# A change to a kernel

A Trainium2 kernel in raw Bass. Each change is traced through the code before it is run; then its result is given, and at the end why.

## The inputs

From the reference program:

~~~python
kernel_name = 'mk_adaln_ffn_d1_seqx_r2_bef02c'
_drawn_inputs = setup_inputs
def setup_inputs(seed: int=0):
    np.random.seed(seed)
    _w = jnp.asarray
    def _rec_inputs():
        import jax
        import jax.numpy as jnp
        _rk = jax.random.key(seed)
        x = -0.000125 + 0.9999 * jax.random.normal(jax.random.fold_in(_rk, 1), (8, 512, 2048), jnp.float32)
        _lenS = 512 - jax.random.randint(jax.random.fold_in(_rk, 7), (8,), 0, max(1, 512 // 4) + 1, jnp.int32)
        _lenS2 = 512 - jax.random.randint(jax.random.fold_in(_rk, 8), (8,), 0, max(1, 512 // 4) + 1, jnp.int32)
        itok_B_3_7 = jax.random.randint(jax.random.fold_in(_rk, 11), (8,), 3, 8, jnp.int32)
        return (x, itok_B_3_7)
    x, itok_B_3_7 = _rec_inputs()
    def _L0_cond_setup():
        import jax, jax.numpy as jnp
        import numpy as np
        RANK = 16
        ALPHA = 16.0
        SCALING = ALPHA / RANK
        N_ADAPTERS = 8
        IN_F = 2048
        OUT_F = 2048
        BATCH = 4
        SEQ = 1024
        key = jax.random.key(seed)
        kx, ka, kb, ki = jax.random.split(key, 4)
        x = jax.random.normal(kx, (BATCH, SEQ, IN_F), dtype=jnp.float32)
        A = jax.random.normal(ka, (N_ADAPTERS, OUT_F, RANK), dtype=jnp.float32) * 0.02
        B = jax.random.normal(kb, (N_ADAPTERS, RANK, IN_F), dtype=jnp.float32) * 0.02
        adapter_ids = jax.random.randint(ki, (BATCH,), 0, N_ADAPTERS, dtype=jnp.int32)
        return {'x': x, 'A': A, 'B': B, 'adapter_ids': adapter_ids}
    _L0_cond_all = _L0_cond_setup()
    _L0_cond_in = {k: v for k, v in _L0_cond_all.items() if k in ('A', 'B')}
    del _L0_cond_all
    def _L0_ffn_setup():
        import jax, jax.numpy as jnp
        import numpy as np
        TOP_K = 2
        SCALING = 32.0 / 64.0
        key = jax.random.key(seed)
        ks = jax.random.split(key, 6)
        Bsz, S, Din, Dout, R, E = (4, 1024, 2048, 2048, 64, 16)
        x = jax.random.normal(ks[0], (Bsz, S, Din), dtype=jnp.float32)
        base_w = jax.random.normal(ks[1], (Dout, Din), dtype=jnp.float32) * 0.02
        base_b = jax.random.normal(ks[2], (Dout,), dtype=jnp.float32) * 0.02
        A = jax.random.normal(ks[3], (R, Din), dtype=jnp.float32) * (1.0 / np.sqrt(Din))
        B = jax.random.normal(ks[4], (E, Dout, R), dtype=jnp.float32) * 0.02
        router_w = jax.random.normal(ks[5], (E, Din), dtype=jnp.float32) * 0.02
        return {'x': x, 'base_w': base_w, 'base_b': base_b, 'A': A, 'B': B, 'router_w': router_w}
    _L0_ffn_all = _L0_ffn_setup()
    _L0_ffn_in = {k: v for k, v in _L0_ffn_all.items() if k in ('base_w', 'base_b', 'A', 'B', 'router_w')}
    del _L0_ffn_all
    return {'x': x, 'itok_B_3_7': itok_B_3_7, 'L0_cond_A': _L0_cond_in['A'], 'L0_cond_B': _L0_cond_in['B'], 'L0_ffn_base_w': _L0_ffn_in['base_w'], 'L0_ffn_base_b': _L0_ffn_in['base_b'], 'L0_ffn_A': _L0_ffn_in['A'], 'L0_ffn_B': _L0_ffn_in['B'], 'L0_ffn_router_w': _L0_ffn_in['router_w']}
def setup_inputs(seed=0):
    import zlib
    import numpy as np
    out = dict(_drawn_inputs(seed))
    spreads = {}
    factors = {'L0_ffn_base_b': 2.768, 'L0_ffn_A': 8.0, 'L0_ffn_B': 8.0, 'L0_ffn_router_w': 8.0}
    for name, (base, spread) in spreads.items():
        noise = np.random.default_rng([zlib.crc32(name.encode()), seed]).standard_normal(out[name].shape)
        drawn = base * np.exp(spread * noise) if base else spread * noise
        out[name] = jnp.asarray(drawn.astype(out[name].dtype))
    for name, factor in factors.items():
        out[name] = (out[name] * factor).astype(out[name].dtype)
    return out
~~~

## The kernel

This version passes the check below. Parts that the changes do not touch are left out, as marked.

~~~python
from contextlib import ExitStack
import concourse.bass as bass
from concourse import mybir
F32 = mybir.dt.float32
F32R = mybir.dt.float32r
I32 = mybir.dt.int32
U32 = mybir.dt.uint32
ALU = mybir.AluOpType
ACT = mybir.ActivationFunctionType
AX = mybir.AxisListType
P = 128
BANK = 512
RING = 8
XRING = 8
def adaln_ffn(nc, x, itok, cond_A, cond_B, base_w, base_b, ffn_A, ffn_B, router_w, out):
    NB, T, D = x.shape
    NAD, _, RK = cond_A.shape
    E, O, R = ffn_B.shape
    NT = T // P
    NC = D // BANK
    KD = D // P
    KC = KD // NC
    OC = O // BANK
    EH = E // 2
    NP = E // 2
    MT = OC * NT
    assert T == BANK and NB * RK == P and NAD * RK == P and 2 * R == P and EH * RK == P and D == O
    W_GROUPS = O // (NT * P)
    PIECES = 2 * W_GROUPS
    NW = PIECES * KD
    TB_R, TB = 2 * RK, 3 * RK
    SQ = 32
    RS = (R + E + SQ - 1) // SQ
    NQ = P // SQ
    XD = D // NQ // 2
    BK = 2 * RK
    ET = BANK // P
    EG = 4
    GROUPS = E // EG * OC
    PER_C = E // EG
    WB = 4
    WN = BANK // 2
    x_v = x.rearrange("b (t p) d -> b p t d", p=P)
    out_v = out.rearrange("b (t p) d -> b p t d", p=P)
    w_q = base_w.rearrange("(g t l) (q d) -> g q l t d", t=WN // SQ, l=SQ, q=NQ)
    bexp_v = ffn_B.rearrange("(i a q) (c p t) r -> c q i p a (t r)", q=2, a=EG, c=OC, t=ET)
    condb_v = cond_B.rearrange("n k d -> (n k) d").rearrange("(t l) (q d) -> q l t d", l=SQ, q=NQ)
    ffna_v = ffn_A.rearrange("(t l) (q d) -> q l t d", l=SQ, q=NQ)
    x_0 = x[0].rearrange("(t l) (q d) -> q l t d", l=SQ, q=NQ)
    x_q = x.rearrange("b (t l) (q g d) -> b g q l t d", l=SQ, q=NQ, g=2)
    condA_q = cond_A.rearrange("n (q a l r) k -> n q l a (r k)", q=NQ, l=SQ, r=2)
    with ExitStack() as ctx:
        def sb(name, shape, dt=F32):
            return ctx.enter_context(nc.sbuf_tensor(name, shape, dt))
        def sem(name):
            return ctx.enter_context(nc.semaphore(name))
        def f32(ap):
            return ap.bitcast(F32)
        g_dram = nc.dram_tensor("g_hilo", (2, P, O), F32, kind="Internal").ap()
        xbuf = [sb(f"xbuf{q}", [P, NT, D]) for q in range(2)]
        xres = xbuf[1]
        xquad = xbuf[0][:, :, :].rearrange("p t d -> p (t d)").rearrange("p (g t d) -> p g t d", g=2, d=XD)
        bexpT = sb("bexpT", [P, OC, NP, BANK])
        with (nc.sbuf_tensor("early", [P, 2, RING, WN], F32) as early,
              nc.sbuf_tensor("early_u", [P, 2, 2, EG, ET * R], F32) as early_u):
            wT = early[:, 0, :, :]
            e_early = [early_u[:, q, l, :, :] for q, l in ((1, 0), (1, 1), (0, 1))]
            a_t = early[:, 1, :, :].rearrange("p l o -> p (l o)").rearrange("p (s m) -> p s m", s=KD)
        h_r = sb("h_r", [P, 2, 2, 2, BANK], F32R)
        u_r = sb("u_r", [P, 2, 2, 2, T], F32R)
        sbx_r = sb("sbx_r", [P, 2, T], F32R)
        gm_r = sb("gm_r", [P, O], F32R)
        xT = sb("xT", [P, XRING, T])
        bT = sb("bT", [P, KD, NB // 2, BK])
        table = sb("table", [P, NB, TB])
        cur = sb("cur", [P, 2, TB])
        tmp = sb("tmp", [P, 2, T])
# ... lines 78 to 80 left out
        spread = sb("spread", [P, 2, P])
        pick = sb("pick", [P, 2, RK])
        mask = sb("mask", [P, 2])
        iota_e = sb("iota_e", [P, E])
        tok = sb("tok", [1, NB], I32)
        mx = sb("mx", [P, NT])
        ex = sb("ex", [P, NT, E])
        ssum = sb("ssum", [P, NT])
        rs = sb("rs", [P, NT])
        top = sb("top", [P, NT, 8])
        sel = xT[:, 0, 0:NT * 2 * E].rearrange("p (t k e) -> p t k e", t=NT, k=2)
        comb = xT[:, 1, 0:NT * E].rearrange("p (t e) -> p t e", t=NT)
        wt2 = xT[:, 1, 128:128 + 2 * NT].rearrange("p (t k) -> p t k", t=NT)
        topf = xT[:, 1, 256:256 + 2 * NT].rearrange("p (t k) -> p t k", t=NT)
        topi = xT[:, 1, 384:384 + 8 * NT].bitcast(U32).rearrange("p (t k) -> p t k", t=NT)
        combk = xT[:, 2:4, :].rearrange("p a (t e k) -> p (a t) e k", e=E, k=RK)
        flat = bexpT[:, :, :, :].rearrange("p c a o -> p (c a o)")
        def carve(at, n):
            return flat[:, at:at + n]
        conda_q = carve(0, D).rearrange("p (n a f) -> p n a f", n=NAD, f=2 * RK)
        condb_q = carve(D, D).rearrange("p (t d) -> p t d", t=P // SQ)
        ffna_q = carve(2 * D, RS * BANK).rearrange("p (t d) -> p t d", t=RS)
        ffnaT = carve(3 * D, KD * RS * SQ).rearrange("p (s m) -> p s m", s=KD)
        xquad0 = carve(4 * D, 4 * D).rearrange("p (t d) -> p t d", d=BANK)
        e_in = e_early + [xT[:, XRING // 2:XRING // 2 + 2, :].rearrange("p a t -> p (a t)")
                          .rearrange("p (a m) -> p a m", a=EG)]
        w_in = [xbuf[b][:, :, :].rearrange("p t d -> p (t d)").rearrange("p (h t d) -> p h t d", h=2, d=BANK)[:, h]
                for b, h in ((1, 0), (1, 1), (0, 0), (0, 1))]
        bias_n = xT[:, XRING // 2:, :].rearrange("p a t -> p (a t)")
        bT_all = xT[:, 0:XRING // 2, :].rearrange("p a t -> p (a t)").rearrange("p (j n k) -> p j n k", n=NAD, k=RK)
        grT = tmp[0:E, :, :].rearrange("e a t -> e (a t)").rearrange("e (b g k) -> e b g k", b=NB, k=RK)
        g_out = [f32(u_r[:, 0, 0, :, :])] * (W_GROUPS - 1) + [tmp[:, :, :]]
        ps = ctx.enter_context(nc.psum_tensor("ps", [P, 8, BANK], F32))
        HB, ACC, MISC, BXB = 2, 4, 6, 7
        s_const, s_idn, s_masks, s_iota = sem("const"), sem("idn"), sem("masks"), sem("iota")
        s_tok, s_conda, s_condb, s_small, s_bias = sem("tok"), sem("conda"), sem("condb"), sem("small"), sem("bias")
        s_load = [[sem(f"w_loaded{k}_half{h}") for k in range(WB)] for h in range(2)]
        s_ein = [sem(f"expert_in{k}") for k in range(4)]
        s_ef, s_ec = sem("experts_flipped"), sem("experts_copied")
        s_store = [sem(f"store{c}") for c in range(OC)]
        s_xres = [sem(f"xres{c}") for c in range(NC)]
        s_x0 = [sem(f"x0_loaded_half{h}") for h in range(2)]
        s_xquad = [sem(f"xquad{g}") for g in range(2)]
        s_gst, s_gm = sem("g_stored"), [sem(f"gm{c}") for c in range(NC)]
        s_biashi, s_biaslo = sem("bias_hi"), sem("bias_lo")
        s_a = sem("a_copied")
        s_wt, s_wmm = sem("w_transposed"), sem("w_used")
        s_ghi, s_glo = sem("g_hi"), sem("g_lo")
        s_fat, s_bT, s_bsel = sem("ffna_transposed"), sem("b_transposed"), sem("b_selected")
        s_sm, s_grs, s_sel, s_table = sem("ga_gr"), sem("gr_copied"), sem("gr_spread"), sem("table_done")
        s_cur = sem("cur")
# ... lines 132 to 137 left out
        s_h, s_hhi, s_hlo = sem("h_done"), sem("h_hi"), sem("h_lo")
        s_acc, s_out = sem("tile_done"), sem("tile_added")
        s_dve, s_gate = sem("dve_chain"), sem("dve_gate")
        DVE_PER_FRONT = 17
        def need(eng, s, v):
            if v > 0:
                eng.wait_ge(s, v)
        class Batch:
            def __init__(self, n):
                self.n, self.half, self.q = n, n // 2, n % 2
        def batches(step):
            for n in range(NB):
                step(Batch(n), Batch(n + 1) if n + 1 < NB else None)
        def is_last(f):
            return f.n + 1 >= NB
        X_AT = {44 + 3 * j: j for j in range(KD)}
        BX_AFTER = {66: 4, 92: 8}
        SLOT_AT = {94: 8, 97: 9, 101: 10, 104: 11, 107: 12, 118: 13, 122: 14}
        SLOT_LAG = 4
        GA_AFTER, SEL_AFTER = 42, 48
        AT_AT, BT_AT, FA_AT, GA_AT, SEL_AT = 6, 24, 40, 46, 54
        H_AFTER = 122
        E_AT = {20: 0, 26: 1, 34: 2, 40: 3, 52: 4, 60: 5, 70: 6, 78: 7, 95: 8, 102: 9, 109: 10, 117: 11}
        E_LATE = {0: 12, 2: 13, 4: 14, 6: 15}
        E_SLOT = (0, 1, 2, 0, 1, 2, 0, 1, 2, 0, 1, 3, 0, 3, 1, 0)
        E_FRESH, EIN_AT = 11, 94
        PIECE_AT, X0_AT = {10: 4, 27: 5, 42: 6, 58: 7}, 26
        GHI_AT, GLO_AT = 34, 38
        XRES_AT, XQ_AT = 96, 110
        EB = 0
        def e_where(g):
            return g // PER_C, g // 2 % 2, g % 2
        def e_users(g):
            return [k for k in range(g) if E_SLOT[k] == E_SLOT[g]]
        def e_next(g):
            return [k for k in range(g + 1, GROUPS) if E_SLOT[k] == E_SLOT[g]][:1]
        def load_experts(eng, g, h):
            c, q, i = e_where(g)
            if e_users(g):
                eng.wait_ge(s_ef, e_users(g)[-1] + 1)
            elif g == E_FRESH:
                eng.wait_ge(s_bxq, KD)
            half = slice(h * (P // 2), (h + 1) * (P // 2))
            eng.dma_start(e_in[E_SLOT[g]][half], bexp_v[c, q, i, half]).then_inc(s_ein[E_SLOT[g]], 16)
        def load_small(eng, qs):
            for q in qs:
                eng.dma_start(ffna_q[q * SQ:(q + 1) * SQ, 0:R // SQ, :], ffna_v[q]).then_inc(s_small, 16)
                eng.dma_start(ffna_q[q * SQ:q * SQ + E, R // SQ, :], router_w[:, q * BANK:(q + 1) * BANK])\
                   .then_inc(s_small, 16)
        def load_cond_b(eng, qs):
            for q in qs:
                eng.dma_start(condb_q[q * SQ:(q + 1) * SQ], condb_v[q]).then_inc(s_condb, 16)
        T_AT = {m: (2 * m, 2 * m + 1) for m in range(8)}
        BX_BEFORE = {4: range(0, 8), 8: range(8, 16)}
        REFILL_AT = {4: 0, 8: 1}
        H_LO_AT = 1
        BXP_AT = 8
        SPREAD_AT, MAX_AT, EXP_AT, TOP_AT, COMB_AT, COMBK_AT = 9, 9, 9, 10, 11, 12
        CT_AT = UP_AT = {13: 0, 14: 1}
        def load_xquad(eng, b, g, qs):
            for q in qs:
                eng.dma_start(xquad[q * SQ:(q + 1) * SQ, g], x_q[b, g, q]).then_inc(s_xquad[g], 16)
        def load_x0(eng, qs):
            for q in qs:
                eng.dma_start(xquad0[q * SQ:(q + 1) * SQ], x_0[q]).then_inc(s_x0[q // 2], 16)
        def load_w(eng, n, qs):
            need(eng, s_wt, (n - WB + 1) * KD)
            for q in qs:
                eng.dma_start(w_in[n % WB][q * SQ:(q + 1) * SQ], w_q[n, q]).then_inc(s_load[q // 2][n % WB], 16)
        def load_xres(eng, b, c):
            eng.dma_start(xres[:, :, c * BANK:(c + 1) * BANK],
                          x_v[b, :, :, c * BANK:(c + 1) * BANK]).then_inc(s_xres[c], 16)
        def xquad_free(eng, f, g):
            eng.wait_ge(s_xe, f.n * KD + (g + 1) * KD // 2)
        def load_cond_a(eng, ns):
            for n in ns:
                for q in range(NQ):
                    eng.dma_start(conda_q[q * SQ:(q + 1) * SQ, n, :, :], condA_q[n, q]).then_inc(s_conda, 16)
        def adapter(eng, b):
            return eng.value_load(tok[0:1, b:b + 1], min_val=0, max_val=NAD - 1)
        block = ctx.enter_context(nc.Block())
        @block.sync
        def _(sp):
            def store_g(g):
                sp.wait_ge(s_glo, g + 1)
                sp.dma_start(g_dram[:, :, g * BANK:(g + 1) * BANK].rearrange("l p o -> p l o"),
                             g_out[g]).then_inc(s_gst, 16)
            def load_gm(b, c):
                for rep in range(2):
                    for l in range(2):
                        row = (2 * rep + l) * RK
                        sp.dma_start(f32(gm_r[row:row + RK, c * BANK:(c + 1) * BANK]),
                                     g_dram[l, b * RK:(b + 1) * RK, c * BANK:(c + 1) * BANK]).then_inc(s_gm[c], 16)
            load_w(sp, 0, (0, 1))
            load_cond_a(sp, range(0, NAD // 2))
            for row in (64, 96):
                sp.dma_start(bias_n[row:row + 1, :], base_b.rearrange("(a o) -> a o", a=1)).then_inc(s_bias, 16)
            load_w(sp, 1, (0, 1))
            load_cond_b(sp, (0, 1))
            load_w(sp, 2, (0, 1))
            sp.wait_ge(s_const, 1)
            load_small(sp, (0, 1))
            load_experts(sp, 0, 0)
            load_w(sp, 3, (0, 1))
            load_experts(sp, 1, 0)
            load_experts(sp, 2, 0)
            load_w(sp, 4, (0, 1))
            load_experts(sp, 3, 0)
            load_experts(sp, 4, 0)
            load_x0(sp, (0, 1))
            load_w(sp, 5, (0, 1))
            load_experts(sp, 5, 0)
            load_experts(sp, 6, 0)
            store_g(0)
            load_w(sp, 6, (0, 1))
            load_experts(sp, 7, 0)
            load_w(sp, 7, (0, 1))
            load_experts(sp, 8, 0)
            load_experts(sp, 9, 0)
            store_g(1)
            load_experts(sp, 10, 0)
            sp.wait_ge(s_gst, 32)
            for c in range(2):
                load_gm(0, c)
            sp.wait_ge(s_wt, 6 * KD)
            for c in range(0, OC, 2):
                load_xres(sp, 0, c)
            load_experts(sp, 11, 0)
            store_g(2)
            load_experts(sp, 12, 0)
            sp.wait_ge(s_wt, 7 * KD)
            load_xquad(sp, 1, 0, (0, 1))
            sp.wait_ge(s_gst, 48)
            load_gm(0, 2)
            load_experts(sp, 13, 0)
            load_experts(sp, 14, 0)
            sp.wait_ge(s_wt, 8 * KD)
            load_xquad(sp, 1, 1, (0, 1))
            store_g(3)
            sp.wait_ge(s_gst, 64)
            load_gm(0, 3)
            load_experts(sp, 15, 0)
            def step(b, f):
                for c in range(OC):
                    if f is None and c == OC - 1:
                        for t in range(NT):
                            sp.wait_ge(s_out, b.n * MT + NT * c + t + 1)
                            sp.dma_start(out_v[b.n, :, t, c * BANK:(c + 1) * BANK],
                                         xres[:, t, c * BANK:(c + 1) * BANK]).then_inc(s_store[c], 16)
                        continue
                    if f is not None and c < 2 and not is_last(f):
                        xquad_free(sp, f, c)
                        load_xquad(sp, f.n + 1, c, range(0, NQ // 2))
                    sp.wait_ge(s_out, b.n * MT + NT * (c + 1))
                    sp.dma_start(out_v[b.n, :, :, c * BANK:(c + 1) * BANK],
                                 xres[:, :, c * BANK:(c + 1) * BANK]).then_inc(s_store[c], 16)
                    if f is None:
                        continue
                    load_gm(f.n, c)
                    if c > 0:
                        reload(b, f, c - 1)
                if f is not None:
                    reload(b, f, OC - 1)
            def reload(b, f, c):
                sp.wait_ge(s_store[c], b.n * 16 + 16)
                load_xres(sp, f.n, c)
            batches(step)
            for c in range(OC):
                sp.wait_ge(s_store[c], 16 * NB + (16 * (NT - 1) if c == OC - 1 else 0))
        @block.gpsimd
        def _(pool):
            pool.memset(ffna_q[:, R // SQ, :], 0.0).then_inc(s_const, 1)
            pool.wait_ge(s_const, 1)
            pool.memset(ident[:, :], 0.0).then_inc(s_idn, 1)
            pool.wait_ge(s_idn, 1)
            pool.affine_select(out=ident[:, :], in_=ident[:, :], compare_op=ALU.not_equal, fill=1.0, base=0,
                               pattern=[[-1, P]], channel_multiplier=1).then_inc(s_idn, 1)
            fills = [(f32(gm_r[64:P, :]), 0.0), (table[:, :, :], 0.0), (f32(sbx_r[64:P, :, :]), 1.0)]
            pool.wait_ge(s_idn, 2)
            for n, (where, value) in enumerate(fills):
                pool.memset(where, value).then_inc(s_const, 1)
                pool.wait_ge(s_const, n + 2)
            pool.iota(iota_e[:, :], [[1, E]], base=0, channel_multiplier=0,
                      allow_small_or_imprecise_dtypes=True).then_inc(s_iota, 1)
            pool.wait_ge(s_iota, 1)
            pool.wait_ge(s_tok, 16)
            ids = [adapter(pool, b) for b in range(NB)]
            pool.wait_ge(s_bias, 32)
            for n, row in enumerate((64, 96)):
                pool.tensor_copy(gm_r[row:row + 1, :], bias_n[row:row + 1, :]).then_inc(s_biashi, 1)
                pool.wait_ge(s_biashi, n + 1)
            pool.tensor_tensor(gm_r[96:97, :], bias_n[96:97, :], f32(gm_r[96:97, :]), ALU.subtract)\
                .then_inc(s_biaslo, 1)
            pool.wait_ge(s_bT, KC)
            pool.wait_ge(s_biaslo, 1)
            for b in range(NB):
                pool.tensor_copy(bT[:, :, b // 2, b % 2 * RK:(b % 2 + 1) * RK],
                                 bT_all[:, :, bass.ds(ids[b], 1), :].rearrange("p j n k -> p j (n k)"))\
                    .then_inc(s_bsel, 1)
            def front(f):
                pool.wait_ge(s_table, 4)
                need(pool, s_h, (f.n - 1) * 2 * OC)
                need(pool, s_lg, f.n - 1)
                pool.tensor_copy(cur[:, f.q, :], table[:, f.n, :]).then_inc(s_cur, 1)
# ... lines 342 to 346 left out
                if f.n == 0:
                    pool.wait_ge(s_ef, E_FRESH)
                for h in range(2):
                    pool.wait_ge(s_uhi, f.n * 2 + h + 1)
                    pool.tensor_tensor(u_r[:, f.q, 1, h, :], tmp[:, h, :], f32(u_r[:, f.q, 0, h, :]),
                                       ALU.subtract).then_inc(s_ulo, 1)
            pool.wait_ge(s_biaslo, 1)
            front(Batch(0))
            def step(b, f):
                if f is not None:
                    front(f)
            batches(step)
        @block.scalar
        def _(act):
            def copy(dst, src):
                return act.activation(dst, src, ACT.Copy)
            act.dma_start(tok[:, :], itok.rearrange("(a b) -> a b", a=1)).then_inc(s_tok, 16)
            load_w(act, 0, (2, 3))
            load_cond_a(act, range(NAD // 2, NAD))
            load_w(act, 1, (2, 3))
            load_cond_b(act, (2, 3))
            load_w(act, 2, (2, 3))
            act.wait_ge(s_const, 1)
            load_small(act, (2, 3))
            load_experts(act, 0, 1)
            load_w(act, 3, (2, 3))
            load_experts(act, 1, 1)
            load_experts(act, 2, 1)
            act.wait_ge(s_idn, 2)
            act.activation(mx[:, 0:1], ident[:, 0:1], ACT.Copy)
            def copy_experts(g):
                act.wait_ge(s_ef, g + 1)
                for k in e_next(g):
                    load_experts(act, k, 1)
                for at, there, count in ((0, s_a, NB), (0, s_bT, KC), (1, s_fat, 2), (1, s_sm, 1),
                                         (2, s_xe, KD)):
                    if g == PER_C * at:
                        act.wait_ge(there, count)
                c, q, i = e_where(g)
                src = ps[:, EB:EB + 2, :].rearrange("p b o -> p (b o)")\
                    .rearrange("p (a h m) -> p a m h", a=EG, h=2)
                dst = bexpT[q * R:(q + 1) * R, c, i * EG:(i + 1) * EG, :].rearrange("r a (m h l) -> r l a m h", h=2, l=2)
                for l in range(2):
                    ins = copy(dst[:, l], src[l * R:(l + 1) * R])
                ins.then_inc(s_ec, 1)
            def g_hi(g):
                act.wait_ge(s_wmm, (g + 1) * 2 * KD)
                need(act, s_gst, 16 * g)
                if g == W_GROUPS - 1:
                    act.wait_ge(s_ulo, 2)
                copy(g_out[g][:, 0, :].bitcast(F32R), ps[:, ACC + g % 2, :]).then_inc(s_ghi, 1)
            def h_hi(b, c):
                for h in range(2):
                    act.wait_ge(s_h, (b.n * OC + c) * 2 + h + 1)
                    if h == 0:
                        need(act, s_acc, (b.n * OC + c - 1) * NT)
                    copy(h_r[:, c % 2, 0, h, :], ps[:, HB + h, :]).then_inc(s_hhi, 1)
            def slot(f, m, refill=True):
                if refill and m in REFILL_AT and not is_last(f):
                    xquad_free(act, f, REFILL_AT[m])
                    load_xquad(act, f.n + 1, REFILL_AT[m], range(NQ // 2, NQ))
                if m == BXP_AT:
                    act.wait_ge(s_bxq, f.n * KD + KD)
# ... lines 410 to 424 left out
                if m == COMBK_AT:
                    act.wait_ge(s_comb, f.n + 1)
                    for a in range(2):
                        copy(combk[:, 2 * a:2 * a + 2].rearrange("p t e k -> p (t e) k"),
                             comb[:, 2 * a:2 * a + 2].rearrange("p t e -> p (t e)").unsqueeze(2)
                             .to_broadcast([P, 2 * E, RK])).then_inc(s_combk, 1)
                if m in UP_AT:
                    h = UP_AT[m]
# ... lines 433 to 437 left out
            for n in range(NW):
                if n in PIECE_AT:
                    load_w(act, PIECE_AT[n], (2, 3))
                if n == X0_AT:
                    load_x0(act, (2, 3))
                if n == EIN_AT:
                    load_experts(act, E_FRESH, 1)
                if n == XRES_AT:
                    act.wait_ge(s_wt, 6 * KD)
                    for c in range(1, OC, 2):
                        load_xres(act, 0, c)
                if n == XQ_AT:
                    act.wait_ge(s_wt, 7 * KD)
                    load_xquad(act, 1, 0, (2, 3))
                if n >= GHI_AT and n % (2 * KD) == GHI_AT % (2 * KD):
                    g_hi(n // (2 * KD) - 1)
                if n in E_AT:
                    copy_experts(E_AT[n])
                if n in SLOT_AT:
                    if SLOT_AT[n] in UP_AT:
                        act.wait_ge(s_gst, 16 * (W_GROUPS - 1))
                    slot(first, SLOT_AT[n], False)
            g_hi(W_GROUPS - 1)
            act.wait_ge(s_wmm, NW)
            h_hi(first, 0)
            act.wait_ge(s_wt, NW)
            load_xquad(act, 1, 1, (2, 3))
            def step(b, f):
                for c in range(OC):
                    for t in range(NT):
                        if t == H_LO_AT:
                            if c < OC - 1:
                                h_hi(b, c + 1)
                            elif f is not None:
                                h_hi(f, 0)
                        if b.n == 0 and c * NT + t in E_LATE:
                            copy_experts(E_LATE[c * NT + t])
                        if f is not None:
                            slot(f, c * NT + t)
            batches(step)
        @block.vector
        def _(dve):
            dve.wait_ge(s_idn, 2)
            dve.tensor_reduce(pick[:, :, :].rearrange("p q k -> p (q k)"),
                              ident[:, :].rearrange("p (g c) -> p c g", c=2 * RK), AX.X, ALU.add)\
               .then_inc(s_masks, 1)
            dve.wait_ge(s_masks, 1)
            dve.tensor_reduce(mask[:, :], pick[:, :, :], AX.X, ALU.add).then_inc(s_masks, 1)
            for q in range(2):
                dve.tensor_copy(spread[:, q, :].rearrange("p (g k) -> p g k", k=RK),
                                pick[:, q, :].unsqueeze(1).to_broadcast([P, P // RK, RK])).then_inc(s_masks, 1)
            dve.wait_ge(s_tok, 16)
            ids = [adapter(dve, b) for b in range(NB)]
            def take_a():
                dve.wait_ge(s_conda, 16 * NAD * NQ)
                for b in range(NB):
                    dve.tensor_copy(a_t[:, :, b * RK:(b + 1) * RK].rearrange("p (a r) k -> p a r k", r=2),
                                    conda_q[:, bass.ds(ids[b], 1), :, :]
                                    .rearrange("p n a (r k) -> p (n a) r k", r=2)).then_inc(s_a, 1)
            def ffna_transposes():
                dve.wait_ge(s_small, 2 * NQ * 16)
                by_r = ffna_q.rearrange("p t (a l r) -> p r a t l", l=SQ, r=2)
                to_r = ffnaT.rearrange("p (a r) (t l) -> p r a t l", r=2, l=SQ)
                for r in range(2):
                    dve.transpose(to_r[:, r], by_r[:, r]).then_inc(s_fat, 1)
            def w_transpose(n):
                g, s = n // KD, n % KD
                if s == 0:
                    for half in range(2):
                        dve.wait_ge(s_load[half][g % WB], (g // WB + 1) * NQ // 2 * 16)
                need(dve, s_wmm, n - RING + 1)
                if n == 0:
                    dve.wait_ge(s_const, 1)
                src = w_in[g % WB].rearrange("p t (a l r) -> p a r t l", l=SQ, r=2)[:, s // 2, s % 2]
                dve.transpose(wT[:, n % RING, :].rearrange("p (t l) -> p t l", l=SQ), src).then_inc(s_wt, 1)
            def b_transposes():
                dve.wait_ge(s_condb, 16 * NQ)
                for i in range(KC):
                    dve.transpose(bT_all[:, 4 * i:4 * i + 4, :, :].rearrange("p j n k -> p j (n k)")
                                  .rearrange("p j (t l) -> p j t l", l=SQ),
                                  condb_q[:, :, i * P:(i + 1) * P].rearrange("p t (j l) -> p j t l", l=SQ))\
                       .then_inc(s_bT, 1)
            def take_ga():
                dve.wait_ge(s_const, 3)
                dve.wait_ge(s_sm, 1)
                ga = ps[:, MISC, 0:P].rearrange("p (b k) -> p b k", b=NB)
                for n in range(2):
                    dve.tensor_scalar(table[n * R:(n + 1) * R, :, n * RK:(n + 1) * RK],
                                      ga[0:R], 0.5, None, ALU.mult).then_inc(s_table, 1)
                dve.tensor_copy(grT, ps[R:R + E, MISC, 0:P].rearrange("p (b k) -> p b k", b=NB).unsqueeze(2)
                                .to_broadcast([E, NB, P // RK, RK])).then_inc(s_grs, 1)
            def take_sel():
                dve.wait_ge(s_sel, 1)
                by_q = ps[:, MISC, P:P + NB * E].rearrange("p (h q e) -> p q h e", q=2, e=E)
                to_q = table[:, :, TB_R:TB_R + E].rearrange("p (h q) e -> p q h e", q=2)
                for q in range(2):
                    dve.tensor_scalar(to_q[:, q], by_q[:, q], mask[:, q:q + 1], None, ALU.mult)\
                       .then_inc(s_table, 1)
            def g_lo(g):
                dve.wait_ge(s_ghi, g + 1)
                dve.tensor_tensor(g_out[g][:, 1, :].bitcast(F32R), ps[:, ACC + g % 2, :], g_out[g][:, 0, :],
                                  ALU.subtract).then_inc(s_glo, 1)
            def h_lo(b, c):
                for h in range(2):
                    dve.wait_ge(s_hhi, (b.n * OC + c) * 2 + h + 1)
                    dve.tensor_tensor(h_r[:, c % 2, 1, h, :], ps[:, HB + h, :], f32(h_r[:, c % 2, 0, h, :]),
                                      ALU.subtract).then_inc(s_hlo, 1)
            def x_transpose(f, j):
                g, i = j // (KD // 2), j % (KD // 2)
                if f.n == 0:
                    src = xquad0[:, :, j * SQ:(j + 1) * SQ]
                    if j == 0:
                        for half in range(2):
                            dve.wait_ge(s_x0[half], NQ // 2 * 16)
                else:
                    src = xquad[:, g, :, i * SQ:(i + 1) * SQ]
                    if i == 0:
                        dve.wait_ge(s_xquad[g], f.n * NQ * 16)
                if j == 0:
                    need(dve, s_ct, f.n * 2)
                if f.n == 1 and j == XRING // 2:
                    dve.wait_ge(s_ef, max(g for g in range(GROUPS) if E_SLOT[g] == E_SLOT[E_FRESH]) + 1)
                need(dve, s_bxq, f.n * KD + j - XRING + 1)
                dve.transpose(xT[:, j % XRING, :].rearrange("p (t l) -> p t l", l=SQ), src).then_inc(s_xe, 1)
            def slot(f, m, x_too=True):
                base = f.n * DVE_PER_FRONT
                at = {MAX_AT: 0, TOP_AT: 1, COMB_AT: 10}.get(m, 0)
                count = [at]
                def link(ins):
                    count[0] += 1
                    return ins.then_inc(s_dve, 1)
                def after(n=None):
                    dve.wait_ge(s_dve, base + (count[0] if n is None else n))
                def wide(ap):
                    return ap.unsqueeze(2).to_broadcast([P, NT, E])
# ... lines 573 to 621 left out
            for n in range(NW):
# ... lines 623 to 631 left out
                if n == SEL_AT:
                    take_sel()
                if n in X_AT:
                    j = X_AT[n]
                    if j == 0:
                        dve.wait_ge(s_bsel, NB)
                    if j == XRING // 2:
                        dve.wait_ge(s_biaslo, 1)
                    x_transpose(first, j)
                if n >= GLO_AT and n % (2 * KD) == GLO_AT % (2 * KD):
                    g_lo(n // (2 * KD) - 1)
                if n - SLOT_LAG in SLOT_AT:
                    slot(first, SLOT_AT[n - SLOT_LAG], False)
            g_lo(W_GROUPS - 1)
            h_lo(first, 0)
            def step(b, f):
                for c in range(OC):
                    for t in range(NT):
                        m = c * NT + t
                        if t == H_LO_AT:
                            if c < OC - 1:
                                h_lo(b, c + 1)
                            elif f is not None:
                                h_lo(f, 0)
                        if f is not None and m == MT - 1:
                            slot(f, m)
                        dve.wait_ge(s_acc, b.n * MT + m + 1)
                        if t == 0:
                            dve.wait_ge(s_xres[c], b.n * 16 + 16)
                        xs = xres[:, t, c * BANK:(c + 1) * BANK]
                        dve.tensor_tensor(xs, ps[:, ACC + t % 2, :], xs, ALU.add).then_inc(s_out, 1)
                        if f is not None and m < MT - 1:
                            slot(f, m)
            batches(step)
        @block.tensor
        def _(pe):
            pe.wait_ge(s_idn, 2)
            def flip(bank, at, src, n=P):
                return pe.transpose(ps[:, bank, at:at + n], src, ident[0:n, 0:n])
            def w_product(n):
                g, s = n // KD, n % KD
                if n == 0:
                    pe.wait_ge(s_a, NB)
                if s == 0:
                    need(pe, s_glo, g // 2 - 1)
                pe.wait_ge(s_wt, n + 1)
                pe.matmul(ps[:, ACC + g // 2 % 2, g % 2 * WN:(g % 2 + 1) * WN], a_t[:, s, :], wT[:, n % RING, :],
                          start=(s == 0), stop=(s == KD - 1)).then_inc(s_wmm, 1)
            def expert_flips(g):
                pe.wait_ge(s_ein[E_SLOT[g]], 32 * (len(e_users(g)) + 1))
                need(pe, s_ec, g)
                for k in range(2 * EG):
                    ins = flip(EB + k // 4, k % 4 * P, e_in[E_SLOT[g]][:, k // 2, k % 2 * P:(k % 2 + 1) * P])
                ins.then_inc(s_ef, 1)
            def ga_products():
                pe.wait_ge(s_fat, 2)
                for s in range(KD):
                    ins = pe.matmul(ps[0:R + E, MISC, 0:P], ffnaT[:, s, 0:R + E], a_t[:, s, :], start=(s == 0),
                                    stop=(s == KD - 1))
                ins.then_inc(s_sm, 1)
            def sel_products():
                pe.wait_ge(s_grs, 1)
                for b in range(NB):
                    ins = pe.matmul(ps[:, MISC, P + b * E:P + (b + 1) * E], grT[:, b].rearrange("e g k -> e (g k)"),
                                    ident[0:E, 0:E], start=True, stop=True)
                ins.then_inc(s_sel, 1)
            def h_products(b, c):
                pe.wait_ge(s_cur, b.n + 1)
                if b.n == 0:
                    pe.wait_ge(s_ec, PER_C * (c + 1))
                for h in range(2):
                    need(pe, s_hlo, (b.n * OC + c - 1) * 2 + h + 1)
                    for j in range(4):
                        ins = pe.matmul(ps[32 * j:32 * j + 32, HB + h, :], cur[:, b.q, 0:2 * RK],
                                        bexpT[:, c, 4 * h + j, :], start=True, stop=True)
                    ins.then_inc(s_h, 1)
            def tile_products(b, c, t):
# ... lines 709 to 713 left out
                if t == 0:
                    pe.wait_ge(s_gm[c], b.n * 64 + 64)
                    pe.wait_ge(s_hlo, (b.n * OC + c) * 2 + 2)
                need(pe, s_out, b.n * MT + m - 1)
                tok_t = slice(t * P, (t + 1) * P)
                for h in range(2):
                    hi, lo = h_r[:, c % 2, 0, h, :], h_r[:, c % 2, 1, h, :]
# ... lines 721 to 725 left out
            def bx_products(f, m):
                for j in BX_BEFORE.get(m, ()):
                    if j == 0:
                        need(pe, s_up, f.n * 2)
                        pe.wait_ge(s_bsel, NB)
                    pe.wait_ge(s_xe, f.n * KD + j + 1)
                    at = j % NQ * SQ
                    pe.matmul(ps[at:at + BK, BXB, :], bT[:, j, f.half, :], xT[:, j % XRING, :],
                              start=(j < NQ), stop=(j >= KD - NQ)).then_inc(s_bxq, 1)
            def slot(f, m):
                if m == SPREAD_AT:
# ... lines 737 to 755 left out
            for n in range(NW):
                if n in E_AT:
                    expert_flips(E_AT[n])
                w_product(n)
# ... lines 760 to 770 left out
            def step(b, f):
                for c in range(OC):
                    if c < OC - 1:
                        h_products(b, c + 1)
                    elif f is not None:
                        h_products(f, 0)
                    if f is not None:
                        bx_products(f, c * NT)
                    for t in range(NT):
                        tile_products(b, c, t)
                        if b.n == 0 and c * NT + t in E_LATE:
                            expert_flips(E_LATE[c * NT + t])
                        if f is not None:
                            slot(f, c * NT + t)
            batches(step)
_INS = ["x", "itok_B_3_7", "L0_cond_A", "L0_cond_B", "L0_ffn_base_w", "L0_ffn_base_b", "L0_ffn_A", "L0_ffn_B",
        "L0_ffn_router_w"]
def kernel(**inputs):
# ... lines 789 to 793 left out
    for name in _INS:
        a = np.ascontiguousarray(inputs[name])
        arrays[f"in_{name}"] = a
        args.append(nc.dram_tensor(f"in_{name}", a.shape, mybir.dt.from_np(a.dtype), kind="ExternalInput").ap())
    shape = inputs["x"].shape
    args.append(nc.dram_tensor("out_0", shape, F32, kind="ExternalOutput").ap())
# ... lines 800 to 803 left out
~~~

## The check

Each version is built for the chip and then run in the instruction-level simulator with its race detector on. The run must end, and the outputs must be finite and agree with the reference within bounds. A version can fail by a data race, a semaphore race, a deadlock, NaN or inf, wrong values, a read of memory that it has not written, or a refusal by the build. The simulator fills memory that was never written with NaN and refuses most reads of bytes that still belong to an earlier tile.

## Change 1, to the kernel above

~~~diff
--- before.py
+++ after.py
@@ -48,7 +48,7 @@
     ffna_v = ffn_A.rearrange("(t l) (q d) -> q l t d", l=SQ, q=NQ)
     x_0 = x[0].rearrange("(t l) (q d) -> q l t d", l=SQ, q=NQ)
     x_q = x.rearrange("b (t l) (q g d) -> b g q l t d", l=SQ, q=NQ, g=2)
-    condA_q = cond_A.rearrange("n (q a l r) k -> n q l a (r k)", q=NQ, l=SQ, r=2)
+    condA_q = cond_A.rearrange("n (p r) k -> p n (r k)", p=P)
     with ExitStack() as ctx:
         def sb(name, shape, dt=F32):
             return ctx.enter_context(nc.sbuf_tensor(name, shape, dt))
@@ -97,7 +97,7 @@
         flat = bexpT[:, :, :, :].rearrange("p c a o -> p (c a o)")
         def carve(at, n):
             return flat[:, at:at + n]
-        conda_q = carve(0, D).rearrange("p (n a f) -> p n a f", n=NAD, f=2 * RK)
+        conda_q = carve(0, D).rearrange("p (n f) -> p n f", n=NAD)
         condb_q = carve(D, D).rearrange("p (t d) -> p t d", t=P // SQ)
         ffna_q = carve(2 * D, RS * BANK).rearrange("p (t d) -> p t d", t=RS)
         ffnaT = carve(3 * D, KD * RS * SQ).rearrange("p (s m) -> p s m", s=KD)
@@ -150,18 +150,18 @@
                 step(Batch(n), Batch(n + 1) if n + 1 < NB else None)
         def is_last(f):
             return f.n + 1 >= NB
-        X_AT = {44 + 3 * j: j for j in range(KD)}
-        BX_AFTER = {66: 4, 92: 8}
-        SLOT_AT = {94: 8, 97: 9, 101: 10, 104: 11, 107: 12, 118: 13, 122: 14}
+        X_AT = {82 + 3 * j // 2: j for j in range(KD)}
+        BX_AFTER = {90: 4, 101: 8}
+        SLOT_AT = {103: 8, 106: 9, 109: 10, 112: 11, 115: 12, 119: 13, 123: 14}
         SLOT_LAG = 4
         GA_AFTER, SEL_AFTER = 42, 48
         AT_AT, BT_AT, FA_AT, GA_AT, SEL_AT = 6, 24, 40, 46, 54
         H_AFTER = 122
-        E_AT = {20: 0, 26: 1, 34: 2, 40: 3, 52: 4, 60: 5, 70: 6, 78: 7, 95: 8, 102: 9, 109: 10, 117: 11}
-        E_LATE = {0: 12, 2: 13, 4: 14, 6: 15}
+        E_AT = {30: 0, 50: 1, 62: 2, 74: 3, 82: 4, 88: 5, 92: 6, 97: 7, 102: 8, 107: 9, 112: 10, 118: 11}
+        E_LATE = {1: 12, 2: 13, 5: 14, 6: 15}
         E_SLOT = (0, 1, 2, 0, 1, 2, 0, 1, 2, 0, 1, 3, 0, 3, 1, 0)
-        E_FRESH, EIN_AT = 11, 94
-        PIECE_AT, X0_AT = {10: 4, 27: 5, 42: 6, 58: 7}, 26
+        E_FRESH, EIN_AT = 11, 103
+        PIECE_AT, X0_AT = {26: 5, 51: 6, 63: 7}, 31
         GHI_AT, GLO_AT = 34, 38
         XRES_AT, XQ_AT = 96, 110
         EB = 0
@@ -209,10 +209,9 @@
                           x_v[b, :, :, c * BANK:(c + 1) * BANK]).then_inc(s_xres[c], 16)
         def xquad_free(eng, f, g):
             eng.wait_ge(s_xe, f.n * KD + (g + 1) * KD // 2)
-        def load_cond_a(eng, ns):
-            for n in ns:
-                for q in range(NQ):
-                    eng.dma_start(conda_q[q * SQ:(q + 1) * SQ, n, :, :], condA_q[n, q]).then_inc(s_conda, 16)
+        def load_cond_a(eng, h):
+            half = slice(h * (P // 2), (h + 1) * (P // 2))
+            eng.dma_start(conda_q[half], condA_q[half]).then_inc(s_conda, 16)
         def adapter(eng, b):
             return eng.value_load(tok[0:1, b:b + 1], min_val=0, max_val=NAD - 1)
         block = ctx.enter_context(nc.Block())
@@ -229,7 +228,7 @@
                         sp.dma_start(f32(gm_r[row:row + RK, c * BANK:(c + 1) * BANK]),
                                      g_dram[l, b * RK:(b + 1) * RK, c * BANK:(c + 1) * BANK]).then_inc(s_gm[c], 16)
             load_w(sp, 0, (0, 1))
-            load_cond_a(sp, range(0, NAD // 2))
+            load_cond_a(sp, 0)
             for row in (64, 96):
                 sp.dma_start(bias_n[row:row + 1, :], base_b.rearrange("(a o) -> a o", a=1)).then_inc(s_bias, 16)
             load_w(sp, 1, (0, 1))
@@ -240,28 +239,27 @@
             load_experts(sp, 0, 0)
             load_w(sp, 3, (0, 1))
             load_experts(sp, 1, 0)
+            load_w(sp, 4, (0, 1))
             load_experts(sp, 2, 0)
-            load_w(sp, 4, (0, 1))
+            load_w(sp, 5, (0, 1))
             load_experts(sp, 3, 0)
+            load_x0(sp, (0, 1))
             load_experts(sp, 4, 0)
-            load_x0(sp, (0, 1))
-            load_w(sp, 5, (0, 1))
+            load_w(sp, 6, (0, 1))
+            store_g(0)
             load_experts(sp, 5, 0)
-            load_experts(sp, 6, 0)
-            store_g(0)
-            load_w(sp, 6, (0, 1))
-            load_experts(sp, 7, 0)
             load_w(sp, 7, (0, 1))
-            load_experts(sp, 8, 0)
+            store_g(1)
+            for g in range(6, 9):
+                load_experts(sp, g, 0)
+            sp.wait_ge(s_wt, 6 * KD)
+            for c in range(0, OC, 2):
+                load_xres(sp, 0, c)
             load_experts(sp, 9, 0)
-            store_g(1)
-            load_experts(sp, 10, 0)
             sp.wait_ge(s_gst, 32)
             for c in range(2):
                 load_gm(0, c)
-            sp.wait_ge(s_wt, 6 * KD)
-            for c in range(0, OC, 2):
-                load_xres(sp, 0, c)
+            load_experts(sp, 10, 0)
             load_experts(sp, 11, 0)
             store_g(2)
             load_experts(sp, 12, 0)
@@ -322,6 +320,7 @@
             pool.wait_ge(s_iota, 1)
             pool.wait_ge(s_tok, 16)
             ids = [adapter(pool, b) for b in range(NB)]
+            pool.wait_ge(s_a, NB)
             pool.wait_ge(s_bias, 32)
             for n, row in enumerate((64, 96)):
                 pool.tensor_copy(gm_r[row:row + 1, :], bias_n[row:row + 1, :]).then_inc(s_biashi, 1)
@@ -362,7 +361,7 @@
                 return act.activation(dst, src, ACT.Copy)
             act.dma_start(tok[:, :], itok.rearrange("(a b) -> a b", a=1)).then_inc(s_tok, 16)
             load_w(act, 0, (2, 3))
-            load_cond_a(act, range(NAD // 2, NAD))
+            load_cond_a(act, 1)
             load_w(act, 1, (2, 3))
             load_cond_b(act, (2, 3))
             load_w(act, 2, (2, 3))
@@ -371,6 +370,7 @@
             load_experts(act, 0, 1)
             load_w(act, 3, (2, 3))
             load_experts(act, 1, 1)
+            load_w(act, 4, (2, 3))
             load_experts(act, 2, 1)
             act.wait_ge(s_idn, 2)
             act.activation(mx[:, 0:1], ident[:, 0:1], ACT.Copy)
@@ -489,17 +489,18 @@
             dve.wait_ge(s_tok, 16)
             ids = [adapter(dve, b) for b in range(NB)]
             def take_a():
-                dve.wait_ge(s_conda, 16 * NAD * NQ)
+                dve.wait_ge(s_conda, 32)
                 for b in range(NB):
-                    dve.tensor_copy(a_t[:, :, b * RK:(b + 1) * RK].rearrange("p (a r) k -> p a r k", r=2),
-                                    conda_q[:, bass.ds(ids[b], 1), :, :]
-                                    .rearrange("p n a (r k) -> p (n a) r k", r=2)).then_inc(s_a, 1)
+                    dve.tensor_copy(a_t[:, :, b * RK:(b + 1) * RK],
+                                    conda_q[:, bass.ds(ids[b], 1), :].rearrange("p n (r k) -> p (n r) k", k=RK))\
+                       .then_inc(s_a, 1)
             def ffna_transposes():
                 dve.wait_ge(s_small, 2 * NQ * 16)
-                by_r = ffna_q.rearrange("p t (a l r) -> p r a t l", l=SQ, r=2)
-                to_r = ffnaT.rearrange("p (a r) (t l) -> p r a t l", r=2, l=SQ)
-                for r in range(2):
-                    dve.transpose(to_r[:, r], by_r[:, r]).then_inc(s_fat, 1)
+                by_r = ffna_q.rearrange("p t (l r) -> p r t l", l=SQ)
+                to_r = ffnaT.rearrange("p r (t l) -> p r t l", l=SQ)
+                for h in range(2):
+                    part = slice(h * KD // 2, (h + 1) * KD // 2)
+                    dve.transpose(to_r[:, part], by_r[:, part]).then_inc(s_fat, 1)
             def w_transpose(n):
                 g, s = n // KD, n % KD
                 if s == 0:
@@ -508,7 +509,7 @@
                 need(dve, s_wmm, n - RING + 1)
                 if n == 0:
                     dve.wait_ge(s_const, 1)
-                src = w_in[g % WB].rearrange("p t (a l r) -> p a r t l", l=SQ, r=2)[:, s // 2, s % 2]
+                src = w_in[g % WB].rearrange("p t (l r) -> p r t l", l=SQ)[:, s]
                 dve.transpose(wT[:, n % RING, :].rearrange("p (t l) -> p t l", l=SQ), src).then_inc(s_wt, 1)
             def b_transposes():
                 dve.wait_ge(s_condb, 16 * NQ)
~~~

### Trace

1. The hunks, in order.
   - `condA_q` and `conda_q` change the split of the 2048 contraction indices, from (q a l r) to (p r) with r=16. `conda_q` becomes [128, 8, 256].
   - `X_AT`, `BX_AFTER`, `SLOT_AT`, `E_AT`, `EIN_AT`, `PIECE_AT` and `X0_AT` get new positions in the 128-step loop, and `E_LATE` gets new ones among the `c * NT + t` steps of batch 0, after that loop.
   - `load_cond_a` becomes one DMA of 64 partitions per queue, on `s_conda`.
   - The SP queue reorders `load_w`, `load_experts`, `load_x0`, `store_g`, `load_xres` and `load_gm`.
   - Pool gains `pool.wait_ge(s_a, NB)`.
   - ACT issues piece 4 before its loop.
   - `take_a`, `ffna_transposes` and `w_transpose` follow the new split.

2. Does the contraction still pair equal indices? `condA_q` gives d = 16p + r, and `take_a` puts r on `a_t`'s s. `w_q` puts d = 512q + c into quadrant q. `"p t (l r) -> p r t l"[:, s]` picks c = 16l + s, and the 32×32 transpose moves l onto the partition. With p = 32q + l, d = 512q + 16l + s = 16p + s, which is `a_t`'s order. `ffnaT` uses the same (l r) with s=r. Partition 37, s=3: 595 in each. `cond_B` and x keep their own untouched pairing.

3. Shapes and legality. The DMA is [64, 8, 256] on both sides, because r and k merge to 256 contiguous elements. `take_a` reads [128, 1, 256] as [128, 16, 16] and writes [128, 16, 16]. The strides 256 and 16 allow (n r) to merge. Each `ffna_transposes` half is [128, 8, 3, 32], two instructions for `s_fat` 2. The w source is [128, 8, 32] with step 16 elements, where step 2 was used before; this is a 32×32-block SBUF-to-SBUF VectorE transpose.

4. Can `s_conda` pass early? There are two DMAs of 16 each, and the only wait is for 32, the full total. The DMA page of the Trainium skill says that only the full increment shows that all data landed; 32 needs both in full. The two halves together write all 128 partitions of `conda_q`.

5. Is the Pool wait a cycle? `s_a` reaches 8 in `take_a`, which needs `s_tok` and `s_conda`. DVE's earlier needs are `s_idn` 2, `s_const` 1 and `s_load`; Pool's increments among these precede the new wait. `take_ga` needs `s_const` 3, also earlier on Pool. No cycle.

6. Front x transposes. `X_AT` gives n = 82, 83, 85, 86, 88, 89, 91, 92, 94, ..., 103, 104; 3j//2 never repeats, so all 16 keys survive. PE after step 90 needs j=7, at DVE step 92, whose ring wait is `s_wmm` ≥ 85; PE has reached 91. j=8 at 94 needs `s_bxq` ≥ 1, produced after 90. PE after 101 needs j=15 at DVE 104, with ring wait 97 against 102 and `s_bxq` ≥ 8. This moves forward.

7. DVE 102 runs `g_lo(2)`, needing ACT's `g_hi(2)` at 98. ACT 97 first runs `copy_experts(7)`, which needs flips at PE 97, after the first x batch. PE 96 needs `s_glo` 2 from DVE 70. So ACT 98 is reached without DVE 102, and there is no cycle.

8. ACT 102 runs `copy_experts(8)`, which waits for `s_xe` 16 because c=2 overwrites `xquad0` at 4D. Flips 8 stand at PE 102, behind the second x batch; DVE 104 supplies that, needing nothing from ACT after 98. ACT 103 then waits for `s_bxq` 16 to load expert 11 into `xT[:, 4:6]`, already met. The overwrite of c=0 at 30 waits for `s_a` and `s_bT`; that of c=1 at 82 waits for `s_fat` and `s_sm`.

9. SP order, by waits: w4 (`s_wt` 16), w5 (32), expert 3 (`s_ef` 1, PE 30), x0, expert 4 (2, PE 50), w6 (48), `store_g(0)` (DVE 38), expert 5 (3, PE 62), w7 (64), `store_g(1)` (DVE 70), experts 6, 7, 8 (`s_ef` 4, 5, 6 at PE 74, 82, 88). Their flips are at 92, 97 and 102, and pieces 4–7 are needed at DVE 64, 80, 96 and 112. Each wait precedes its consumer. The xres loads wait for 96, when pieces 4 and 5 have left `xbuf[1]`. Experts 9 and 10 wait for `s_ef` 7 and 8, before flips at 107 and 112.

10. ACT's side. Piece 4 before the loop waits for `s_wt` 16, and PE and DVE reach it without ACT's loop. Piece 5 at 26 needs DVE 31, and flips 0 at PE 30 need only loads already issued. Piece 6 at 51 needs 48 and piece 7 at 63 needs 64, with ring wait 56. `PIECE_AT` no longer holds 4, so nothing loads twice.

11. Slots. The bodies are partly left out; only printed lines are judged. ACT 115 waits for `s_comb`, from DVE slot 11 at step 116, which needs `s_wmm` 109. PE flips 10 at 112 need copy 9, at ACT 107, ahead of that wait. Flips 11 at 118 need copy 10 at ACT 112. The last DVE slot is at 123+4=127, inside the loop of 128. ACT's UP slots wait for `s_gst` 48; SP's `store_g(2)` follows expert 11's load and needs `s_glo` 3.

12. `E_LATE` at 1, 2, 5, 6. At m=1 ACT runs `h_hi(0,1)` before copy 12; it needs `s_h` from the start of c=0 and `s_acc` 0. Flips 13 at m=2 precede DVE's j=4 wait for `s_ef` 14, placed after add 2. At m=5, `h_hi(0,2)` needs `s_acc` 4, already reached. Flips 15 at m=6 need SP's load, which waits for `s_ef` 13, reached at m=1. `h_products(0,3)` needs `s_ec` 16 only before m=8.

13. Overlays. Pool's write of `u_r[:, 0, 1]` covers expert slot 2, last flipped as g=8, and `pool.wait_ge(s_ef, E_FRESH)` asks for 11. `g_out` uses early_u's spare (0,0) part. `h_r` lies over wT and `a_t`, and ACT waits for `s_wmm` NW before `h_hi(first, 0)`.

14. No fault is found. The riskiest new access is the overwrite of `xquad0` by copy 8, now at step 102 while the last transposes come at 104; `(2, s_xe, KD)` closes it. The remaining doubt is in unseen slot lines under the moved schedule. The forecast is a pass.

Verdict before the run: it passes the check (chance of passing: 88 in 100).

### Result

The version passed the check. It also gave the right result on a Trainium2 chip.

## Why change 1 passed

A near version deadlocked:

~~~text
DeadlockException: Deadlock detected!
simulate(): machine quiescent with 11 timeline(s) still parked — deadlock:
  Core 0: ACT waits for DVE, DVE waits for ACT.
  Core 0: ACT is stuck at I-810 (Activation, kernel.py:361): u_product (Sem166) is 1 and must be >= 2. DVE I-1781 (TensorTensor, kernel.py:621) would add 1, but comes 73 instructions after I-1654, where DVE is stuck; 13 more instructions would add to it.
  Core 0: DVE is stuck at I-1654 (TensorTensor, kernel.py:539): g_hi (Sem145) is 3 and must be >= 4. ACT I-814 (Activation, kernel.py:361) would add 1, but comes 2 instructions after I-810, where ACT is stuck.
[cut]
~~~

From that version to this one:

~~~diff
--- before.py
+++ after.py
@@ -153,5 +153,5 @@
         X_AT = {82 + 3 * j // 2: j for j in range(KD)}
         BX_AFTER = {90: 4, 101: 8}
-        SLOT_AT = {103: 8, 106: 9, 109: 10, 112: 11, 115: 12, 120: 13, 124: 14}
+        SLOT_AT = {103: 8, 106: 9, 109: 10, 112: 11, 115: 12, 119: 13, 123: 14}
         SLOT_LAG = 4
         GA_AFTER, SEL_AFTER = 42, 48
~~~

The schedule could most easily have broken at the end of the 128-step first loop (NW = 2·4·16). ACT runs slot m at n in `SLOT_AT`. DVE runs it four steps later, under `if n - SLOT_LAG in SLOT_AT`, inside `for n in range(NW)`. The passing `123: 14` puts DVE's slot 14 at 127, the last step and before `g_lo(W_GROUPS - 1)`.

The near version has `124: 14`, so DVE would need step 128, which the loop never reaches. ACT still ran slot 14 at 124, ahead of `g_hi(W_GROUPS - 1)`. The message fits: ACT waits for `u_product` 2 while it is 1. DVE, past its loop, waits in `g_lo(3)` for `g_hi` 4 while it is 3. The named adder, I-1781, comes 73 instructions after that wait, and ACT's `g_hi` comes 2 instructions after its own stop. `120: 13` gives 124, inside the loop, and likely supplied the 1; the lines behind `u_product` are not printed.

The deciding rule comes from the code: every `SLOT_AT` key plus `SLOT_LAG` must be below NW. The kernel before the change kept it with `122: 14`, hence 126. The simulator pass covers the check, and the separate chip run gave the right result.

The trace in hindsight. Step 11 decided it: "the last DVE slot is at 123+4=127, inside the loop of 128" is exactly the margin that the near version lost. Step 14 names the `xquad0` overwrite as the riskiest access; `(2, s_xe, KD)` does close it, but the near run broke at the slot margin instead. Steps 6, 7, 8, 11 and 12 rest partly on left-out lines, for where the x batches are called or for what the slots hold; of these, only step 11 says so. The result settles the doubt left in step 14 about the unseen slot lines under the moved schedule.

To carry over. When positions in an unrolled loop are moved and another engine runs the same table with a lag, check that the last key plus the lag still falls inside the loop, and that each later wait on the other engine still finds its producer ahead of it.
